# A change to a kernel

A Trainium2 kernel in raw Bass. Each change is traced through the code before it is run; then its result is given, and at the end why.

## The inputs

From the reference program:

~~~python
kernel_name = 'mk_xattn_ffn_d1_seqx_r2_b9f7f2'
~~~

The reference program's inputs, by name, type and shape:

~~~text
x: float32 [2, 2048, 512]
ctx_1024: float32 [2, 128, 512]
mask_Bx1xS2_bk0: bool [2, 1, 128]
L0_xattn_W_Q: float32 [512, 512]
L0_xattn_W_K: float32 [512, 512]
L0_xattn_W_V: float32 [512, 512]
L0_xattn_W_O: float32 [512, 512]
L0_ffn_weight: float32 [512, 512]
L0_ffn_bias: float32 [512]
~~~

## The kernel

This version passes the check below. Parts that the changes do not touch are left out, as marked.

~~~python
from contextlib import ExitStack
import numpy as np
import concourse.bass as bass
from concourse import mybir
F32 = mybir.dt.float32
F32R = mybir.dt.float32r
U8 = mybir.dt.uint8
U32 = mybir.dt.uint32
ALU = mybir.AluOpType
ACT = mybir.ActivationFunctionType
AX_X = mybir.AxisListType.X
P = 128
HEADS = 16
QBLOCK = 32
FP6_MAX = 7.5
EPS_LN = 1e-5
EPS_SCALE = 1e-30
EXP_MASK = 0x7F800000
MAGIC = 1.5 * 2.0 ** 20
TIE = 1.5 * 2.0 ** -22
MASKED = -30000.0
def attention_ffn(nc, x, ctx, mask, w_q, w_k, w_v, w_o, w_f, bias, out):
    B, S, D = x.shape
    NKEY = ctx.shape[1]
    assert NKEY == P and D == 512 and B == 2
    KC = D // P
    DH = D // HEADS
    HPC = P // DH
    TILES = 4
    TOK = TILES * P
    BLOCKS = B * S // TOK
    SCALE = 1.0 / float(np.sqrt(np.float32(DH)))
    VW = DH + 1
    NB = D // QBLOCK
    STACK = 3 * DH + 1
    Q_BANK = (1, 0, 0, 1)
    WO_BANK = (0, 1, 0, 1)
    FF_BANK = (0, 1, 0, 1)
# ... lines 39 to 41 left out
    with ExitStack() as es:
        def sb(name, shape, dt=F32):
            return es.enter_context(nc.sbuf_tensor(name, shape, dt))
        def sem(name):
            return es.enter_context(nc.semaphore(name))
        wq = [sb(f"wq_{s}", [P, KC, D], F32R) for s in ("hi", "lo")]
        wo = [sb(f"wo_{s}", [P, KC, D], F32R) for s in ("hi", "lo")]
        wf = [sb(f"wf_{s}", [P, KC, D], F32R) for s in ("hi", "lo")]
# ... lines 50 to 54 left out
        x_in = sb("x_in", [P, TILES, D])
        xn = sb("xn", [P, 2, D])
        xnT = [sb(f"xnT_{s}", [P, KC, TOK], F32R) for s in ("hi", "lo")]
        qT = [sb(f"qT_{s}", [P, KC, TOK], F32R) for s in ("hi", "lo")]
# ... lines 59 to 61 left out
        probs = sb("probs", [P, 2 * HPC, TOK])
        rsum = sb("rsum", [P, 2, 2 * HPC])
        attn = sb("attn", [P, TILES, D])
        attnT = [sb(f"attnT_{s}", [P, KC, P], F32R) for s in ("hi", "lo")]
        x_res = sb("x_res", [P, 2, D])
        x1 = sb("x1", [P, TILES, D])
        xq = sb("xq", [P, D])
        tq = sb("tq", [P, D])
        mg = sb("mg", [P, D])
        xd = sb("xd", [P, D])
        xdT = [sb(f"xdT_{s}", [P, KC, P], F32R) for s in ("hi", "lo")]
        stats = sb("stats", [P, 2, TILES, 6])
        mv = sb("mv", [P, 2, TILES, 2])
        veps = sb("veps", [P, 2, TILES])
        rstd = sb("rstd", [P, 2, TILES])
        mhalf = sb("mhalf", [P, TILES])
        amax = sb("amax", [P, NB])
        scl = sb("scl", [P, NB])
        rscl = sb("rscl", [P, NB])
        m_row = sb("m_row", [P, B, P], U8)
        m_col = sb("m_col", [P, B], U8)
        w_kv = probs
        w_stage = attn
        ctx_sb = xn
        ctxT = x1[:, B:2 * B, :]
        kT = attnT
        m_rowf = x1[:, 0, P:2 * P]
        v_rowf = x1[:, 0, 2 * P:3 * P]
        pick = x1[:, 0:B, 0:P]
# ... lines 91 to 94 left out
        bank = [es.enter_context(nc.psum_tensor(f"bank{i}", [P, 512], F32)) for i in range(8)]
        bank_tf = bank[0]
        bank_tb = bank[1]
        bank_g = bank[2:4]
        bank_s = bank[4:6]
        bank_m = bank[6:8]
        def banks4(b):
            return b[:].rearrange("p (k t) -> p k t", k=KC)
        mask_in = sem("mask_in")
# ... lines 104 to 115 left out
        ctxT_full = sem("ctxT_full")
# ... lines 117 to 127 left out
        x_full = sem("x_full")
        f_stat = sem("f_stat")
        f_var = sem("f_var")
        f_rstd = sem("f_rstd")
        xn_ready = sem("xn_ready")
        t1_full = sem("t1_full")
        xnT_hi = sem("xnT_hi")
        xnT_ready = sem("xnT_ready")
# ... lines 136 to 150 left out
        attnT_hi = sem("attnT_hi")
        attnT_ready = sem("attnT_ready")
        x_res_full = [sem(f"x_res_full{i}") for i in range(2)]
        wo_full = sem("wo_full")
        x1_ready = sem("x1_ready")
        b_stat = sem("b_stat")
        b_var = sem("b_var")
        b_rstd = sem("b_rstd")
        x1b_ready = sem("x1b_ready")
        xq_ready = sem("xq_ready")
        amax_ready = sem("amax_ready")
        scl_ready = sem("scl_ready")
        rscl_ready = sem("rscl_ready")
        tq_ready = sem("tq_ready")
# ... lines 165 to 168 left out
        xd_ready = sem("xd_ready")
# ... lines 170 to 174 left out
        stored = [sem(f"stored{i}") for i in range(TILES)]
        block = es.enter_context(nc.Block())
        ORDER = [
            "f load", "o t2 2", "o nrm 0", "b mx 3 0", "o wo 2", "o rnd 0", "o nrm 1", "o t2 3", "b mx 0 1",
            "o wo 3", "o t3 0", "o rnd 1", "o nrm 2", "b mx 1 1", "o ff 0", "b mx 2 1", "f ln", "o t3 1",
            "o rnd 2", "o nrm 3", "b mx 3 1", "o ff 1", "b mt", "f t1 0", "o t3 2", "o rnd 3", "f t1 1", "f t1 2",
            "f t1 3", "o ff 2", "f q 0", "b st 0", "o t3 3", "b st 1", "f q 1", "b st 2", "b pv 0", "b st 3",
            "o ff 3", "b st 4", "b pv 1", "b st 5", "f q 2", "b st 6", "b pv 2", "b st 7", "f q 3", "b pv 3",
            "f mx 0 0", "b t2 0", "f mx 1 0", "b wo 0", "b t2 1", "f mx 2 0", "b wo 1",
        ]
        def run(eng, stages, weights=None):
            def step(fb, bb, ob):
                for stage in ORDER:
                    side, what, *i = stage.split()
                    blk = {"f": fb, "b": bb, "o": ob}[side]
                    if blk is not None and what in stages:
                        stages[what](*blk, *map(int, i))
            step((0, 0, 0), None, None)
            if weights:
                weights()
            step((1, 0, 1), (0, 0, 0), None)
            with eng.Fori(0, BLOCKS // 2 - 1) as n:
                step((2 * n + 2, n + 1, 0), (2 * n + 1, n, 1), (2 * n, n, 0))
                step((2 * n + 3, n + 1, 1), (2 * n + 2, n + 1, 0), (2 * n + 1, n, 1))
            last = BLOCKS // 2 - 1
            step(None, (BLOCKS - 1, last, 1), (BLOCKS - 2, last, 0))
            step(None, None, (BLOCKS - 1, last, 1))
        def last_block(b):
            return isinstance(b, int) and b == BLOCKS - 1
        def wait_apart(eng, begun, *waits):
            waits = [(on, v if isinstance(v, int) else eng.to_reg(v)) for on, v in waits]
            eng.wait_ge(begun, 1)
            for on, v in waits:
                eng.wait_ge(on, v)
        @block.sync
        def _(sp):
            for b in range(B):
                sp.dma_start(m_col[:, b:b + 1], mask[b].rearrange("o k -> k o")).then_inc(mask_in, 16)
                sp.dma_start(m_row[:, b, :], mask[b].to_broadcast([P, P])).then_inc(mask_in, 16)
            for b in range(B):
                sp.dma_start(ctx_sb[:, b, :], ctx[b]).then_inc(ctx_in, 16)
            for i, w in enumerate((w_k, w_v)):
                sp.dma_start(w_kv[:, i * KC:(i + 1) * KC, :], w.rearrange("(k p) n -> p k n", p=P)).then_inc(wkv_in, 16)
            sp.dma_start(w_stage[:], w_q.rearrange("(k p) n -> p k n", p=P)).then_inc(wq_in, 16)
            sp.dma_start(bias_all[:], bias.rearrange("(o n) -> o n", o=1).to_broadcast([P, D])).then_inc(bias_in, 16)
            def load(b, n, bt):
                if isinstance(b, int) and b == 0:
                    sp.dma_start(x_in[:], x_blk[n, bt]).then_inc(x_full, 16)
                    for kb in range(B):
                        sp.wait_ge(k_lo, KC * (kb + 1))
                        for r, part in enumerate((0, 0, 1)):
                            for j in range(HPC):
                                sp.dma_start(k_stack[r * DH:(r + 1) * DH, kb, j:HEADS:HPC, :].bitcast(F32),
                                             kT[part][j * DH:(j + 1) * DH, :, :].bitcast(F32)).then_inc(k_stacked, 16)
                    return
                wait_apart(sp, x_full, (xn_ready, TILES * b))
                sp.dma_start(x_in[:], x_blk[n, bt]).then_inc(x_full, 16)
            def q(b, n, bt, c):
                if c % 2 == 0:
                    return
                st_done = HEADS * b - (HEADS // 2 if c == 1 else 0)
                wait_apart(sp, x_full, (qT_ready, KC * b + c + 1), *([] if isinstance(b, int) and b == 0 else
                                                                     [(st_full, st_done)]))
                for r, part in enumerate((0, 1, 0)):
                    for j in range(HPC):
                        sp.dma_start(q_stack[r * DH:(r + 1) * DH, (c - 1) * HPC + j:(c + 1) * HPC:HPC, :].bitcast(F32),
                                     qT[part][j * DH:(j + 1) * DH, c - 1:c + 1, :].bitcast(F32)).then_inc(
                                         q_stacked[c // 2], 16)
            def mt(b, n, bt):
                wait_apart(sp, x_full, (negmax_ready, b + 1))
                sp.dma_start(q_stack[3 * DH:STACK, :, :].bitcast(F32), neg_max[:, :].bitcast(F32)).then_inc(max_stacked, 16)
            def res(b, n, bt, i):
                wait_apart(sp, x_full, (x1_ready, TILES * b + i - 1 if i > 1 else TILES * b))
                sp.dma_start(x_res[:, i % 2, :], x_tile[n, bt, i]).then_inc(x_res_full[i % 2], 16)
            def pv(b, n, bt, g):
                if g < 2:
                    res(b, n, bt, g)
            def t2(b, n, bt, i):
                if i > 1:
                    res(b, n, bt, i)
            def ff(b, n, bt, i):
                wait_apart(sp, x_full, (o_ready, TILES * b + i + 1))
                sp.dma_start(out_tile[n, bt, i], x1[:, i, :]).then_inc(stored[i], 16)
            def weights():
                sp.wait_ge(w_lo, 1)
                sp.dma_start(w_stage[:], w_o.rearrange("(k p) n -> p k n", p=P)).then_inc(wo_in, 16)
                sp.wait_ge(w_lo, 2)
                sp.dma_start(w_stage[:], w_f.rearrange("(i p) n -> p i n", p=P)).then_inc(wf_in, 16)
            run(sp, {"load": load, "q": q, "mt": mt, "pv": pv, "t2": t2, "ff": ff}, weights)
            for i in range(TILES):
                sp.wait_ge(stored[i], 16 * BLOCKS)
        @block.gpsimd
        def _(pool):
            nc.gpsimd.memset(ident[:], 0.0).then_inc(const_raw, 1)
            nc.gpsimd.memset(upper[:], 1.0).then_inc(const_raw, 1)
            nc.gpsimd.memset(mhalf[:], -0.5).then_inc(const_raw, 1)
            pool.wait_ge(const_raw, 3)
            nc.gpsimd.memset(k_stack[3 * DH:STACK].bitcast(F32), 1.0).then_inc(const_raw, 1)
            pool.wait_ge(const_raw, 4)
            nc.gpsimd.memset(v_ones[:, :, :, DH:VW], 1.0).then_inc(const_raw, 1)
            pool.wait_ge(const_raw, 5)
            nc.gpsimd.affine_select(out=ident[:], in_=ident[:], compare_op=ALU.not_equal, fill=1.0, base=0,
                                    pattern=[[-1, P]], channel_multiplier=1).then_inc(const_ready, 1)
            nc.gpsimd.affine_select(out=upper[:], in_=upper[:], compare_op=ALU.is_gt, fill=0.0, base=0,
                                    pattern=[[1, P]], channel_multiplier=-1).then_inc(const_ready, 1)
            def per_block(t, v):
                return v[:].rearrange("p (n o) -> p n o", o=1).to_broadcast([P, NB, QBLOCK])
            def blocks(t):
                return t[:].rearrange("p (n e) -> p n e", e=QBLOCK)
            def over_scales(m):
                pool.wait_ge(rscl_ready, m + 1)
                pool.wait_ge(xd_ready, m)
                nc.gpsimd.tensor_tensor(blocks(tq), blocks(xq), per_block(tq, rscl), ALU.mult).then_inc(tq_ready, 1)
            def times_scales(m):
                pool.wait_ge(sum_ready, m + 1)
                nc.gpsimd.tensor_tensor(tq[:], tq[:], mg[:], ALU.subtract).then_inc(grid_ready, 1)
                pool.wait_ge(grid_ready, m + 1)
                pool.wait_ge(t3_full, m)
                nc.gpsimd.tensor_tensor(blocks(xd), blocks(tq), per_block(tq, scl), ALU.mult).then_inc(xd_ready, 1)
            def ln(b, n, bt):
                pool.wait_ge(f_var, b + 1)
                nc.gpsimd.tensor_tensor(rstd[:, 0, :], veps[:, 0, :], mhalf[:], ALU.pow).then_inc(f_rstd, 1)
            def wo_(b, n, bt, i):
                pool.wait_ge(b_var, TILES * b + i + 1)
                nc.gpsimd.tensor_tensor(rstd[:, 1, i:i + 1], veps[:, 1, i:i + 1], mhalf[:, 0:1],
                                        ALU.pow).then_inc(b_rstd, 1)
            def nrm(b, n, bt, i):
                over_scales(TILES * b + i + KC)
                nc.gpsimd.tensor_tensor(x1[:, i, :], x1[:, i, :], bias_all[:], ALU.add).then_inc(x1b_ready, 1)
            def rnd(b, n, bt, i):
                times_scales(TILES * b + i + KC)
            def weights():
                for i in range(KC):
                    over_scales(i)
                    times_scales(i)
                pool.wait_ge(bias_in, 16)
            run(pool, {"ln": ln, "wo": wo_, "nrm": nrm, "rnd": rnd}, weights)
        @block.scalar
        def _(act):
            def copy(dst, src, ready, scale=1.0):
                nc.scalar.activation(dst, src, ACT.Copy, scale=scale).then_inc(ready, 1)
            for b in range(B):
                for c in range(KC):
                    act.wait_ge(k_full, KC * b + c + 1)
                    if b and c == 0:
                        act.wait_ge(k_stacked, 16 * 3 * HPC)
                    copy(kT[0][:, c, :], bank_g[c % 2][:, 0:P], k_hi)
            act.wait_ge(wq_in, 16)
            copy(wq[0][:], w_stage[:], w_hi)
            def t1(b, n, bt, i):
                act.wait_ge(q_full, KC * b)
                act.wait_ge(t1_full, TILES * b + i + 1)
                copy(xnT[0][:, :, i * P:(i + 1) * P], banks4(bank_tf), xnT_hi)
            def q(b, n, bt, c):
                act.wait_ge(q_stacked[c // 2], 16 * 3 * HPC * b)
                act.wait_ge(q_full, KC * b + c + 1)
                copy(qT[0][:, c, :], bank_g[Q_BANK[c]][:], qT_hi)
            def mt(b, n, bt):
                act.wait_ge(max_stacked, 16 * b)
                act.wait_ge(mt_full, b + 1)
                copy(neg_max[:, :], bank_tf[0:HEADS, :], negmax_ready, scale=-1.0)
            def st(b, n, bt, pair):
                g = 2 * pair // HPC
                act.wait_ge(pv_full, 2 * (KC * b + g - 1) if g > 1 else 2 * KC * b)
                for h in range(2 * pair, 2 * pair + 2):
                    act.wait_ge(st_full, HEADS * b + h + 1)
                    nc.scalar.activation(probs[:, h % (2 * HPC), :], bank_s[h % 2][:], ACT.Exp,
                                         bias=mask_bias[:, bt:bt + 1], scale=SCALE).then_inc(probs_ready, 1)
            def t2(b, n, bt, i):
                act.wait_ge(wo_full, TILES * b + i)
                act.wait_ge(t2_full, TILES * b + i + 1)
                copy(attnT[0][:], banks4(bank_tf), attnT_hi)
            def t3(b, n, bt, i):
                act.wait_ge(ff_full, TILES * b + i)
                act.wait_ge(t3_full, TILES * b + i + 1 + KC)
                copy(xdT[0][:], banks4(bank_tb), xdT_hi)
            def weights():
                act.wait_ge(wo_in, 16)
                copy(wo[0][:], w_stage[:], w_hi)
                for i in range(KC):
                    act.wait_ge(t3_full, i + 1)
                    copy(wf[0][:, :, i * P:(i + 1) * P], banks4(bank_tb), xdT_hi)
            run(act, {"t1": t1, "q": q, "mt": mt, "st": st, "t2": t2, "t3": t3}, weights)
        @block.vector
        def _(dve):
            def lo(dst, src, hi_part, ready):
                nc.vector.tensor_tensor(dst, src, hi_part.bitcast(F32), ALU.subtract).then_inc(ready, 1)
            step_count = [0]
            def mask_chain(ins):
                step_count[0] += 1
                ins.then_inc(mask_step, 1)
                dve.wait_ge(mask_step, step_count[0])
            dve.wait_ge(mask_in, 16 * 2 * B)
            mask_chain(nc.vector.tensor_copy(m_colf[:], m_col[:]))
            mask_chain(nc.vector.tensor_scalar(mask_bias[:], m_colf[:], MASKED, None, ALU.mult))
            nc.vector.tensor_scalar(v_colf[:], m_colf[:], -1.0, 1.0, ALU.mult, ALU.add).then_inc(valid_ready, 1)
            dve.wait_ge(before_full, 1)
            mask_chain(nc.vector.tensor_scalar(first[:], bank_g[0][:, 0:B], 0.0, None, ALU.is_equal))
# ... lines 373 to 380 left out
            for b in range(B):
                dve.wait_ge(ctxT_full, b + 1)
                nc.vector.tensor_copy(ctxT[:, b, :], bank_m[b][:]).then_inc(ctxT_ready, 1)
            for b in range(B):
# ... lines 385 to 389 left out
                                      bank_s[b][:].rearrange("p (h d) -> p h d", d=DH)).then_inc(v_ready, 1)
            dve.wait_ge(w_hi, 1)
            lo(wq[1][:], w_stage[:], wq[0][:], w_lo)
            def scales(m):
                nc.vector.tensor_reduce(amax[:], xq[:].rearrange("p (n e) -> p n e", e=QBLOCK), AX_X, ALU.max,
                                        apply_absolute_value=True).then_inc(amax_ready, 1)
                dve.wait_ge(amax_ready, m + 1)
                dve.wait_ge(xd_ready, m)
                nc.vector.tensor_scalar(scl[:], amax[:], 1.0 / FP6_MAX, EPS_SCALE, ALU.mult,
                                        ALU.max).then_inc(scl_ready, 1)
                dve.wait_ge(scl_ready, m + 1)
                nc.vector.reciprocal(rscl[:], scl[:]).then_inc(rscl_ready, 1)
            def round_to_grid(m):
                dve.wait_ge(tq_ready, m + 1)
                nc.vector.tensor_scalar(mg[:].bitcast(U32), tq[:].bitcast(U32), EXP_MASK, None,
                                        ALU.bitwise_and).then_inc(exp_ready, 1)
                dve.wait_ge(exp_ready, m + 1)
                nc.vector.tensor_scalar(mg[:], mg[:], 1.0, MAGIC, ALU.max, ALU.mult).then_inc(mg_ready, 1)
                dve.wait_ge(mg_ready, m + 1)
                nc.vector.scalar_tensor_tensor(tq[:], tq[:], -TIE, mg[:], ALU.add, ALU.add).then_inc(sum_ready, 1)
            def normalise(b, i):
                dve.wait_ge(t1_full, TILES * b + i - 1 if i > 1 else TILES * b)
                nc.vector.tensor_scalar(xn[:, i % 2, :], x_in[:, i, :], mv[:, 0, i, 0:1], rstd[:, 0, i:i + 1],
                                        ALU.subtract, ALU.mult).then_inc(xn_ready, 1)
            def ln(b, n, bt):
                if isinstance(b, int) and b == 0:
                    dve.wait_ge(ctxT_full, B)
                dve.wait_ge(x_full, 16 * (b + 1))
                for i in range(TILES):
                    nc.vector.bn_stats(stats[:, 0, i, :], x_in[:, i, :]).then_inc(f_stat, 1)
                wait_apart(dve, x_full, (f_stat, 2 * TILES * b + TILES))
                for i in range(TILES):
                    nc.vector.bn_aggr(mv[:, 0, i, :], stats[:, 0, i, :]).then_inc(f_stat, 1)
                dve.wait_ge(f_stat, 2 * TILES * (b + 1))
                nc.vector.tensor_scalar(veps[:, 0, :], mv[:, 0, :, 1], EPS_LN, None, ALU.add).then_inc(f_var, 1)
                dve.wait_ge(f_rstd, b + 1)
                normalise(b, 0)
                normalise(b, 1)
            def t1(b, n, bt, i):
                dve.wait_ge(xnT_hi, TILES * b + i + 1)
                lo(xnT[1][:, :, i * P:(i + 1) * P], banks4(bank_tf), xnT[0][:, :, i * P:(i + 1) * P], xnT_ready)
                if i + 2 < TILES:
                    normalise(b, i + 2)
            def q(b, n, bt, c):
                dve.wait_ge(qT_hi, KC * b + c + 1)
                lo(qT[1][:, c, :], bank_g[Q_BANK[c]][:], qT[0][:, c, :], qT_ready)
            def mx(b, n, bt, i, half):
                for g in range(2 * half, 2 * half + 2):
                    dve.wait_ge(mx_full, 2 * (2 * TILES * b + TILES * half + i) + g % 2 + 1)
                    nc.vector.tensor_reduce(row_max[:, i, g * HPC:(g + 1) * HPC],
                                            bank_s[g % 2][:].rearrange("p (h k) -> p h k", k=P), AX_X,
                                            ALU.max).then_inc(mx_ready, 1)
            def pv(b, n, bt, g):
                if g == 0:
                    dve.wait_ge(t2_full, TILES * b)
                for pair in range(2):
                    u = 2 * (KC * b + g) + pair
                    dve.wait_ge(pv_full, u + 1)
                    got = bank_m[pair][:, 0:2 * HPC * VW].rearrange("p (h w) -> p h w", w=VW)
                    nc.vector.reciprocal(rsum[:, pair, :], got[:, :, DH]).then_inc(rsum_ready, 1)
                    dve.wait_ge(rsum_ready, u + 1)
                    nc.vector.tensor_tensor(
                        attn[:, 2 * pair:2 * pair + 2, g * P:(g + 1) * P].rearrange("p i (h d) -> p i h d", d=DH),
                        got[:, :, 0:DH].rearrange("p (i h) d -> p i h d", i=2),
                        rsum[:, pair, :].rearrange("p (i h o) -> p i h o", i=2, o=1).to_broadcast([P, 2, HPC, DH]),
                        ALU.mult).then_inc(attn_ready, 1)
            def t2(b, n, bt, i):
                dve.wait_ge(attnT_hi, TILES * b + i + 1)
                lo(attnT[1][:], banks4(bank_tf), attnT[0][:], attnT_ready)
            def wo_(b, n, bt, i):
                t = TILES * b + i
                dve.wait_ge(x_res_full[i % 2], 16 * (2 * b + i // 2 + 1))
                dve.wait_ge(stored[i], 16 * b)
                dve.wait_ge(wo_full, t + 1)
                nc.vector.tensor_tensor(x1[:, i, :], bank_g[WO_BANK[i]][:], x_res[:, i % 2, :], ALU.add).then_inc(x1_ready, 1)
                dve.wait_ge(x1_ready, t + 1)
                nc.vector.bn_stats(stats[:, 1, i, :], x1[:, i, :]).then_inc(b_stat, 1)
                wait_apart(dve, x_full, (b_stat, 2 * t + 1))
                nc.vector.bn_aggr(mv[:, 1, i, :], stats[:, 1, i, :]).then_inc(b_stat, 1)
                dve.wait_ge(b_stat, 2 * t + 2)
                nc.vector.tensor_scalar(veps[:, 1, i:i + 1], mv[:, 1, i, 1:2], EPS_LN, None, ALU.add).then_inc(b_var, 1)
            def nrm(b, n, bt, i):
                t = TILES * b + i
                dve.wait_ge(b_rstd, t + 1)
                dve.wait_ge(tq_ready, t + KC)
                nc.vector.tensor_scalar(xq[:], x1[:, i, :], mv[:, 1, i, 0:1], rstd[:, 1, i:i + 1], ALU.subtract,
                                        ALU.mult).then_inc(xq_ready, 1)
                dve.wait_ge(xq_ready, t + 1)
                scales(t + KC)
            def rnd(b, n, bt, i):
                round_to_grid(TILES * b + i + KC)
            def t3(b, n, bt, i):
                dve.wait_ge(xdT_hi, TILES * b + i + KC + 1)
                lo(xdT[1][:], banks4(bank_tb), xdT[0][:], xdT_ready)
            def ff(b, n, bt, i):
                t = TILES * b + i
                dve.wait_ge(x1b_ready, t + 1)
                dve.wait_ge(ff_full, t + 1)
                nc.vector.tensor_tensor(x1[:, i, :], bank_g[FF_BANK[i]][:], x1[:, i, :],
                                        ALU.add).then_inc(o_ready, 1)
            def weights():
                dve.wait_ge(w_hi, 2)
                lo(wo[1][:], w_stage[:], wo[0][:], w_lo)
                dve.wait_ge(wf_in, 16)
                for i in range(KC):
                    dve.wait_ge(tq_ready, i)
                    nc.vector.tensor_copy(xq[:], w_stage[:, i, :]).then_inc(wf_row, 1)
                    dve.wait_ge(wf_row, i + 1)
                    scales(i)
                    round_to_grid(i)
                    dve.wait_ge(xdT_hi, i + 1)
                    lo(wf[1][:, :, i * P:(i + 1) * P], banks4(bank_tb), wf[0][:, :, i * P:(i + 1) * P], xdT_ready)
            run(dve, {"ln": ln, "t1": t1, "q": q, "mx": mx, "pv": pv, "t2": t2, "wo": wo_, "nrm": nrm, "rnd": rnd,
                      "t3": t3, "ff": ff}, weights)
        @block.tensor
        def _(pe):
            def transpose4(dst, src):
                for k in range(KC):
                    last = nc.tensor.transpose(dst[:, k * P:(k + 1) * P], src[:, k * P:(k + 1) * P], ident[:])
                return last
            def product(dst, lhs, rhs):
                terms = [(k, a, c) for k in range(KC) for a, c in ((0, 0), (0, 1), (1, 0))]
                for n, (k, a, c) in enumerate(terms):
                    last = nc.tensor.matmul(dst, lhs(a, k), rhs(c, k), start=n == 0, stop=n == len(terms) - 1)
                return last
            pe.wait_ge(const_ready, 2)
            pe.wait_ge(valid_ready, 1)
            nc.tensor.matmul(bank_g[0][:, 0:B], upper[:], v_colf[:], start=True, stop=True).then_inc(before_full, 1)
            pe.wait_ge(ctx_in, 16 * B)
            for b in range(B):
                pe.wait_ge(pick_ready, b + 1)
                for k in range(KC):
                    last = nc.tensor.matmul(bank_m[b][:, k * P:(k + 1) * P], ctx_sb[:, b, k * P:(k + 1) * P],
                                            pick[:, b, :], start=True, stop=True)
                last.then_inc(ctxT_full, 1)
            pe.wait_ge(wkv_in, 16 * 2)
            for b in range(B):
# ... lines 527 to 538 left out
            def t1(b, n, bt, i):
                pe.wait_ge(xn_ready, TILES * b + i + 1)
                if i == 0:
                    pe.wait_ge(negmax_ready, b)
                else:
                    pe.wait_ge(xnT_ready, TILES * b + i)
                transpose4(bank_tf, xn[:, i % 2, :]).then_inc(t1_full, 1)
            def q(b, n, bt, c):
                if c == 0:
                    pe.wait_ge(xnT_ready, TILES * (b + 1))
                    if isinstance(b, int) and b == 0:
                        pe.wait_ge(w_lo, 1)
                        pe.wait_ge(k_lo, KC * B)
                if c == 2:
                    pe.wait_ge(qT_ready, KC * b + 2)
                elif not isinstance(b, int):
                    pe.wait_ge(o_ready, TILES * b + (2, 3, 0, 4)[c] - 2 * TILES)
                elif c == 3:
                    pe.wait_ge(qT_ready, KC * b + 1)
                product(bank_g[Q_BANK[c]][:], lambda a, k: wq[a][:, k, c * P:(c + 1) * P],
                        lambda a, k: xnT[a][:, k, :]).then_inc(q_full, 1)
            def mx(b, n, bt, i, half):
                if i == 0:
                    pe.wait_ge(q_stacked[half], 16 * 3 * HPC * (b + 1))
                    if half == 0 and isinstance(b, int) and b < B:
                        pe.wait_ge(k_stacked, 16 * 3 * HPC * B)
                for g in range(2 * half, 2 * half + 2):
                    if i == 0 and g < 2:
                        if isinstance(b, int) and b == 0:
                            pe.wait_ge(v_ready, B)
                        else:
                            pe.wait_ge(probs_ready, HEADS * b)
                    else:
                        pe.wait_ge(mx_ready, 2 * (2 * TILES * b + TILES * half + i) + g % 2 - 1)
                    for j in range(HPC):
                        h = g * HPC + j
                        last = nc.tensor.matmul(bank_s[g % 2][:, j * P:(j + 1) * P],
                                                q_stack[0:3 * DH, h, i * P:(i + 1) * P],
                                                k_stack[0:3 * DH, bt, h, :], start=True, stop=True)
                    last.then_inc(mx_full, 1)
            def mt(b, n, bt):
                pe.wait_ge(mx_ready, KC * TILES * (b + 1))
                pe.wait_ge(attnT_ready, TILES * b)
                for i in range(TILES):
                    last = nc.tensor.transpose(bank_tf[0:HEADS, i * P:(i + 1) * P], row_max[:, i, :], ident[:])
                last.then_inc(mt_full, 1)
            def st(b, n, bt, pair):
                if pair == 0:
                    pe.wait_ge(max_stacked, 16 * (b + 1))
                for h in range(2 * pair, 2 * pair + 2):
                    pe.wait_ge(probs_ready, HEADS * b + h - 1 if h > 1 else HEADS * b)
                    nc.tensor.matmul(bank_s[h % 2][:], k_stack[0:STACK, bt, h, :], q_stack[0:STACK, h, :],
                                     start=True, stop=True).then_inc(st_full, 1)
            def pv(b, n, bt, g):
                pe.wait_ge(probs_ready, HEADS * b + (g + 1) * HPC)
                for pair in range(2):
                    if not (isinstance(b, int) and b == 0 and g == 0):
                        pe.wait_ge(attn_ready, 2 * (KC * b + g) + pair - 1)
                    for i in range(2):
                        for j in range(HPC):
                            h, at = g * HPC + j, (i * HPC + j) * VW
                            last = nc.tensor.matmul(bank_m[pair][:, at:at + VW],
                                                    probs[:, h % (2 * HPC), (2 * pair + i) * P:(2 * pair + i + 1) * P],
                                                    v_ones[:, bt, h, :], start=True, stop=True)
                    last.then_inc(pv_full, 1)
            def t2(b, n, bt, i):
                if i == 0:
                    pe.wait_ge(attn_ready, 2 * KC * (b + 1))
                    if not last_block(b):
                        pe.wait_ge(xnT_ready, TILES * (b + 2))
                else:
                    pe.wait_ge(attnT_ready, TILES * b + i)
                transpose4(bank_tf, attn[:, i, :]).then_inc(t2_full, 1)
            def wo_(b, n, bt, i):
                pe.wait_ge(attnT_ready, TILES * b + i + 1)
                if i > 1:
                    pe.wait_ge(x1_ready, TILES * b + i - 1)
                elif last_block(b):
                    pe.wait_ge(o_ready, TILES * b)
                else:
                    pe.wait_ge(qT_ready, KC * (b + 1) + i + 3)
                product(bank_g[WO_BANK[i]][:], lambda a, k: attnT[a][:, k, :], lambda a, k: wo[a][:, k, :]).then_inc(
                    wo_full, 1)
            def t3(b, n, bt, i):
                pe.wait_ge(xd_ready, KC + TILES * b + i + 1)
                pe.wait_ge(xdT_ready, KC + TILES * b + i)
                transpose4(bank_tb, xd).then_inc(t3_full, 1)
            def ff(b, n, bt, i):
                pe.wait_ge(xdT_ready, KC + TILES * b + i + 1)
                if i < 2:
                    pe.wait_ge(x1_ready, TILES * b + i + 3)
                elif i == 2:
                    pe.wait_ge(o_ready, TILES * b + 1)
                elif isinstance(b, int) and b > BLOCKS - 3:
                    pe.wait_ge(o_ready, TILES * b + 2)
                else:
                    pe.wait_ge(qT_ready, KC * (b + 2) + 1)
                product(bank_g[FF_BANK[i]][:], lambda a, k: xdT[a][:, k, :], lambda a, k: wf[a][:, k, :]).then_inc(
                    ff_full, 1)
            def weights():
                for i in range(KC):
                    pe.wait_ge(xd_ready, i + 1)
                    pe.wait_ge(xdT_ready, i)
                    transpose4(bank_tb, xd).then_inc(t3_full, 1)
                pe.wait_ge(v_ready, B)
            run(pe, {"t1": t1, "q": q, "mx": mx, "mt": mt, "st": st, "pv": pv, "t2": t2, "wo": wo_, "t3": t3,
                     "ff": ff}, weights)
_INS = ["x", "ctx_1024", "mask_Bx1xS2_bk0", "L0_xattn_W_Q", "L0_xattn_W_K", "L0_xattn_W_V", "L0_xattn_W_O",
        "L0_ffn_weight", "L0_ffn_bias"]
def kernel(**inputs):
# ... lines 649 to 652 left out
    for name in _INS:
        a = np.ascontiguousarray(inputs[name])
        arrays[f"in_{name}"] = a
        args.append(nc.dram_tensor(f"in_{name}", a.shape, mybir.dt.from_np(a.dtype), kind="ExternalInput").ap())
    out = nc.dram_tensor("out_x", args[0].shape, F32, kind="ExternalOutput").ap()
# ... lines 658 to 661 left out
~~~

## The check

Each version is built for the chip and then run in the instruction-level simulator with its race detector on. The run must end, and the outputs must be finite and agree with the reference within bounds. A version can fail by a data race, a semaphore race, a deadlock, NaN or inf, wrong values, a read of memory that it has not written, or a refusal by the build. The simulator fills memory that was never written with NaN and refuses most reads of bytes that still belong to an earlier tile.

## Change 1, to the kernel above

~~~diff
--- before.py
+++ after.py
@@ -62,7 +62,7 @@
         probs = sb("probs", [P, 2 * HPC, TOK])
         rsum = sb("rsum", [P, 2, 2 * HPC])
         attn = sb("attn", [P, TILES, D])
-        attnT = [sb(f"attnT_{s}", [P, KC, P], F32R) for s in ("hi", "lo")]
+        attnT = [sb(f"attnT_{s}", [P, 2, KC, P], F32R) for s in ("hi", "lo")]
         x_res = sb("x_res", [P, 2, D])
         x1 = sb("x1", [P, TILES, D])
         xq = sb("xq", [P, D])
@@ -73,18 +73,20 @@
         stats = sb("stats", [P, 2, TILES, 6])
         mv = sb("mv", [P, 2, TILES, 2])
         veps = sb("veps", [P, 2, TILES])
+        nmean = sb("nmean", [P, 2, TILES])
         rstd = sb("rstd", [P, 2, TILES])
+        shift = sb("shift", [P, 2, TILES])
         mhalf = sb("mhalf", [P, TILES])
         amax = sb("amax", [P, NB])
-        scl = sb("scl", [P, NB])
-        rscl = sb("rscl", [P, NB])
+        scl = sb("scl", [P, 2, NB])
+        rscl = sb("rscl", [P, 2, NB])
         m_row = sb("m_row", [P, B, P], U8)
         m_col = sb("m_col", [P, B], U8)
         w_kv = probs
         w_stage = attn
         ctx_sb = xn
         ctxT = x1[:, B:2 * B, :]
-        kT = attnT
+        kT = [t[:, 0] for t in attnT]
         m_rowf = x1[:, 0, P:2 * P]
         v_rowf = x1[:, 0, 2 * P:3 * P]
         pick = x1[:, 0:B, 0:P]
@@ -129,6 +131,7 @@
         f_stat = sem("f_stat")
         f_var = sem("f_var")
         f_rstd = sem("f_rstd")
+        f_shift = sem("f_shift")
         xn_ready = sem("xn_ready")
         t1_full = sem("t1_full")
         xnT_hi = sem("xnT_hi")
@@ -156,6 +159,7 @@
         b_stat = sem("b_stat")
         b_var = sem("b_var")
         b_rstd = sem("b_rstd")
+        b_shift = sem("b_shift")
         x1b_ready = sem("x1b_ready")
         xq_ready = sem("xq_ready")
         amax_ready = sem("amax_ready")
@@ -175,12 +179,17 @@
         stored = [sem(f"stored{i}") for i in range(TILES)]
         block = es.enter_context(nc.Block())
         ORDER = [
-            "f load", "o t2 2", "o nrm 0", "b mx 3 0", "o wo 2", "o rnd 0", "o nrm 1", "o t2 3", "b mx 0 1",
-            "o wo 3", "o t3 0", "o rnd 1", "o nrm 2", "b mx 1 1", "o ff 0", "b mx 2 1", "f ln", "o t3 1",
-            "o rnd 2", "o nrm 3", "b mx 3 1", "o ff 1", "b mt", "f t1 0", "o t3 2", "o rnd 3", "f t1 1", "f t1 2",
-            "f t1 3", "o ff 2", "f q 0", "b st 0", "o t3 3", "b st 1", "f q 1", "b st 2", "b pv 0", "b st 3",
-            "o ff 3", "b st 4", "b pv 1", "b st 5", "f q 2", "b st 6", "b pv 2", "b st 7", "f q 3", "b pv 3",
-            "f mx 0 0", "b t2 0", "f mx 1 0", "b wo 0", "b t2 1", "f mx 2 0", "b wo 1",
+            "o t2 2", "f load", "b mr 2 0", "o x1 0", "o t2l 2", "b mx 3 0", "o sc 0", "o wo 2", "b mr 3 0",
+            "o t2 3", "o x1 1", "o t2l 3", "o rnd 0", "b mx 0 1", "o sc 1", "o wo 3", "b mr 0 1", "o bi 0",
+            "o x1 2", "o t3 0", "o t3l 0", "o rnd 1", "b mx 1 1", "o bi 1", "o ff 0", "o sc 2", "o x1 3", "b mr 1 1",
+            "b mx 2 1", "o t3 1", "o t3l 1", "o rnd 2", "f ln", "o ff 1", "o sc 3", "o bi 2", "b mr 2 1",
+            "b mx 3 1", "o out 0", "f xn 0", "f xn 1", "b mr 3 1", "f t1 0", "o t3 2", "f t1l 0", "o rnd 3",
+            "b mt", "o t3l 2", "f xn 2", "f t1 1", "f t1l 1", "o out 1", "f xn 3", "o bi 3", "f t1 2", "f t1l 2",
+            "o ff 2", "f t1 3", "f t1l 3", "f q 0", "b st 0", "f ql 0", "o t3 3", "o t3l 3", "b st 1", "o out 2",
+            "f q 1", "f ql 1", "b st 2", "b pv 0", "b av 0", "b st 3", "o ff 3", "b st 4", "b pv 1", "o out 3",
+            "b av 1", "b st 5", "f q 2", "f ql 2", "b st 6", "b pv 2", "b av 2", "b st 7", "f q 3", "b pv 3",
+            "f ql 3", "b av 3", "f mx 0 0", "b t2 0", "b t2l 0", "f mr 0 0", "f mx 1 0", "b t2 1", "b wo 0",
+            "b t2l 1", "f mr 1 0", "f mx 2 0", "b wo 1",
         ]
         def run(eng, stages, weights=None):
             def step(fb, bb, ob):
@@ -252,7 +261,7 @@
             def t2(b, n, bt, i):
                 if i > 1:
                     res(b, n, bt, i)
-            def ff(b, n, bt, i):
+            def store(b, n, bt, i):
                 wait_apart(sp, x_full, (o_ready, TILES * b + i + 1))
                 sp.dma_start(out_tile[n, bt, i], x1[:, i, :]).then_inc(stored[i], 16)
             def weights():
@@ -260,7 +269,7 @@
                 sp.dma_start(w_stage[:], w_o.rearrange("(k p) n -> p k n", p=P)).then_inc(wo_in, 16)
                 sp.wait_ge(w_lo, 2)
                 sp.dma_start(w_stage[:], w_f.rearrange("(i p) n -> p i n", p=P)).then_inc(wf_in, 16)
-            run(sp, {"load": load, "q": q, "mt": mt, "pv": pv, "t2": t2, "ff": ff}, weights)
+            run(sp, {"load": load, "q": q, "mt": mt, "pv": pv, "t2": t2, "out": store}, weights)
             for i in range(TILES):
                 sp.wait_ge(stored[i], 16 * BLOCKS)
         @block.gpsimd
@@ -277,38 +286,46 @@
                                     pattern=[[-1, P]], channel_multiplier=1).then_inc(const_ready, 1)
             nc.gpsimd.affine_select(out=upper[:], in_=upper[:], compare_op=ALU.is_gt, fill=0.0, base=0,
                                     pattern=[[1, P]], channel_multiplier=-1).then_inc(const_ready, 1)
-            def per_block(t, v):
-                return v[:].rearrange("p (n o) -> p n o", o=1).to_broadcast([P, NB, QBLOCK])
+            def per_block(v):
+                return v.rearrange("p (n o) -> p n o", o=1).to_broadcast([P, NB, QBLOCK])
             def blocks(t):
                 return t[:].rearrange("p (n e) -> p n e", e=QBLOCK)
-            def over_scales(m):
+            def over_scales(m, m0):
                 pool.wait_ge(rscl_ready, m + 1)
                 pool.wait_ge(xd_ready, m)
-                nc.gpsimd.tensor_tensor(blocks(tq), blocks(xq), per_block(tq, rscl), ALU.mult).then_inc(tq_ready, 1)
-            def times_scales(m):
+                nc.gpsimd.tensor_tensor(blocks(tq), blocks(xq), per_block(rscl[:, m0 % 2, :]), ALU.mult).then_inc(
+                    tq_ready, 1)
+            def times_scales(m, m0):
                 pool.wait_ge(sum_ready, m + 1)
                 nc.gpsimd.tensor_tensor(tq[:], tq[:], mg[:], ALU.subtract).then_inc(grid_ready, 1)
                 pool.wait_ge(grid_ready, m + 1)
                 pool.wait_ge(t3_full, m)
-                nc.gpsimd.tensor_tensor(blocks(xd), blocks(tq), per_block(tq, scl), ALU.mult).then_inc(xd_ready, 1)
+                nc.gpsimd.tensor_tensor(blocks(xd), blocks(tq), per_block(scl[:, m0 % 2, :]), ALU.mult).then_inc(
+                    xd_ready, 1)
             def ln(b, n, bt):
-                pool.wait_ge(f_var, b + 1)
+                pool.wait_ge(f_var, 2 * (b + 1))
                 nc.gpsimd.tensor_tensor(rstd[:, 0, :], veps[:, 0, :], mhalf[:], ALU.pow).then_inc(f_rstd, 1)
-            def wo_(b, n, bt, i):
-                pool.wait_ge(b_var, TILES * b + i + 1)
-                nc.gpsimd.tensor_tensor(rstd[:, 1, i:i + 1], veps[:, 1, i:i + 1], mhalf[:, 0:1],
-                                        ALU.pow).then_inc(b_rstd, 1)
-            def nrm(b, n, bt, i):
-                over_scales(TILES * b + i + KC)
+                pool.wait_ge(f_rstd, b + 1)
+                nc.gpsimd.tensor_tensor(shift[:, 0, :], nmean[:, 0, :], rstd[:, 0, :], ALU.mult).then_inc(f_shift, 1)
+            def x1_(b, n, bt, i):
+                at = (slice(None), 1, slice(i, i + 1))
+                pool.wait_ge(b_var, 2 * (TILES * b + i + 1))
+                nc.gpsimd.tensor_tensor(rstd[at], veps[at], mhalf[:, 0:1], ALU.pow).then_inc(b_rstd, 1)
+                pool.wait_ge(b_rstd, TILES * b + i + 1)
+                nc.gpsimd.tensor_tensor(shift[at], nmean[at], rstd[at], ALU.mult).then_inc(b_shift, 1)
+            def sc(b, n, bt, i):
+                over_scales(TILES * b + i + KC, i)
+            def rnd(b, n, bt, i):
+                times_scales(TILES * b + i + KC, i)
+            def bi(b, n, bt, i):
+                pool.wait_ge(xq_ready, TILES * b + i + 1)
                 nc.gpsimd.tensor_tensor(x1[:, i, :], x1[:, i, :], bias_all[:], ALU.add).then_inc(x1b_ready, 1)
-            def rnd(b, n, bt, i):
-                times_scales(TILES * b + i + KC)
             def weights():
                 for i in range(KC):
-                    over_scales(i)
-                    times_scales(i)
+                    over_scales(i, i)
+                    times_scales(i, i)
                 pool.wait_ge(bias_in, 16)
-            run(pool, {"ln": ln, "wo": wo_, "nrm": nrm, "rnd": rnd}, weights)
+            run(pool, {"ln": ln, "x1": x1_, "sc": sc, "rnd": rnd, "bi": bi}, weights)
         @block.scalar
         def _(act):
             def copy(dst, src, ready, scale=1.0):
@@ -321,6 +338,19 @@
                     copy(kT[0][:, c, :], bank_g[c % 2][:, 0:P], k_hi)
             act.wait_ge(wq_in, 16)
             copy(wq[0][:], w_stage[:], w_hi)
+            def normalise(dst, src, half, i, ready):
+                nc.scalar.activation(dst, src, ACT.Identity, bias=shift[:, half, i:i + 1],
+                                     scale=rstd[:, half, i:i + 1]).then_inc(ready, 1)
+            def xn_(b, n, bt, i):
+                if isinstance(b, int) and b == 0 and i == 0:
+                    act.wait_ge(ctxT_full, B)
+                act.wait_ge(t1_full, TILES * b + i - 1 if i > 1 else TILES * b)
+                act.wait_ge(f_shift, b + 1)
+                normalise(xn[:, i % 2, :], x_in[:, i, :], 0, i, xn_ready)
+            def sc(b, n, bt, i):
+                act.wait_ge(tq_ready, TILES * b + i + KC)
+                act.wait_ge(b_shift, TILES * b + i + 1)
+                normalise(xq[:], x1[:, i, :], 1, i, xq_ready)
             def t1(b, n, bt, i):
                 act.wait_ge(q_full, KC * b)
                 act.wait_ge(t1_full, TILES * b + i + 1)
@@ -341,9 +371,9 @@
                     nc.scalar.activation(probs[:, h % (2 * HPC), :], bank_s[h % 2][:], ACT.Exp,
                                          bias=mask_bias[:, bt:bt + 1], scale=SCALE).then_inc(probs_ready, 1)
             def t2(b, n, bt, i):
-                act.wait_ge(wo_full, TILES * b + i)
+                act.wait_ge(wo_full, TILES * b + i - 1 if i > 1 else TILES * b)
                 act.wait_ge(t2_full, TILES * b + i + 1)
-                copy(attnT[0][:], banks4(bank_tf), attnT_hi)
+                copy(attnT[0][:, i % 2], banks4(bank_tf), attnT_hi)
             def t3(b, n, bt, i):
                 act.wait_ge(ff_full, TILES * b + i)
                 act.wait_ge(t3_full, TILES * b + i + 1 + KC)
@@ -354,7 +384,7 @@
                 for i in range(KC):
                     act.wait_ge(t3_full, i + 1)
                     copy(wf[0][:, :, i * P:(i + 1) * P], banks4(bank_tb), xdT_hi)
-            run(act, {"t1": t1, "q": q, "mt": mt, "st": st, "t2": t2, "t3": t3}, weights)
+            run(act, {"xn": xn_, "t1": t1, "q": q, "mt": mt, "st": st, "t2": t2, "sc": sc, "t3": t3}, weights)
         @block.vector
         def _(dve):
             def lo(dst, src, hi_part, ready):
@@ -390,15 +420,16 @@
                                       bank_s[b][:].rearrange("p (h d) -> p h d", d=DH)).then_inc(v_ready, 1)
             dve.wait_ge(w_hi, 1)
             lo(wq[1][:], w_stage[:], wq[0][:], w_lo)
-            def scales(m):
+            def scales(m, m0):
                 nc.vector.tensor_reduce(amax[:], xq[:].rearrange("p (n e) -> p n e", e=QBLOCK), AX_X, ALU.max,
                                         apply_absolute_value=True).then_inc(amax_ready, 1)
                 dve.wait_ge(amax_ready, m + 1)
-                dve.wait_ge(xd_ready, m)
-                nc.vector.tensor_scalar(scl[:], amax[:], 1.0 / FP6_MAX, EPS_SCALE, ALU.mult,
+                if not (isinstance(m, int) and m < 2):
+                    dve.wait_ge(xd_ready, m - 1)
+                nc.vector.tensor_scalar(scl[:, m0 % 2, :], amax[:], 1.0 / FP6_MAX, EPS_SCALE, ALU.mult,
                                         ALU.max).then_inc(scl_ready, 1)
                 dve.wait_ge(scl_ready, m + 1)
-                nc.vector.reciprocal(rscl[:], scl[:]).then_inc(rscl_ready, 1)
+                nc.vector.reciprocal(rscl[:, m0 % 2, :], scl[:, m0 % 2, :]).then_inc(rscl_ready, 1)
             def round_to_grid(m):
                 dve.wait_ge(tq_ready, m + 1)
                 nc.vector.tensor_scalar(mg[:].bitcast(U32), tq[:].bitcast(U32), EXP_MASK, None,
@@ -407,39 +438,29 @@
                 nc.vector.tensor_scalar(mg[:], mg[:], 1.0, MAGIC, ALU.max, ALU.mult).then_inc(mg_ready, 1)
                 dve.wait_ge(mg_ready, m + 1)
                 nc.vector.scalar_tensor_tensor(tq[:], tq[:], -TIE, mg[:], ALU.add, ALU.add).then_inc(sum_ready, 1)
-            def normalise(b, i):
-                dve.wait_ge(t1_full, TILES * b + i - 1 if i > 1 else TILES * b)
-                nc.vector.tensor_scalar(xn[:, i % 2, :], x_in[:, i, :], mv[:, 0, i, 0:1], rstd[:, 0, i:i + 1],
-                                        ALU.subtract, ALU.mult).then_inc(xn_ready, 1)
             def ln(b, n, bt):
-                if isinstance(b, int) and b == 0:
-                    dve.wait_ge(ctxT_full, B)
                 dve.wait_ge(x_full, 16 * (b + 1))
                 for i in range(TILES):
                     nc.vector.bn_stats(stats[:, 0, i, :], x_in[:, i, :]).then_inc(f_stat, 1)
-                wait_apart(dve, x_full, (f_stat, 2 * TILES * b + TILES))
+                wait_apart(dve, x_full, (xn_ready, TILES * b), (f_stat, 2 * TILES * b + TILES))
                 for i in range(TILES):
                     nc.vector.bn_aggr(mv[:, 0, i, :], stats[:, 0, i, :]).then_inc(f_stat, 1)
                 dve.wait_ge(f_stat, 2 * TILES * (b + 1))
                 nc.vector.tensor_scalar(veps[:, 0, :], mv[:, 0, :, 1], EPS_LN, None, ALU.add).then_inc(f_var, 1)
-                dve.wait_ge(f_rstd, b + 1)
-                normalise(b, 0)
-                normalise(b, 1)
-            def t1(b, n, bt, i):
+                nc.vector.tensor_scalar(nmean[:, 0, :], mv[:, 0, :, 0], -1.0, None, ALU.mult).then_inc(f_var, 1)
+            def t1l(b, n, bt, i):
                 dve.wait_ge(xnT_hi, TILES * b + i + 1)
                 lo(xnT[1][:, :, i * P:(i + 1) * P], banks4(bank_tf), xnT[0][:, :, i * P:(i + 1) * P], xnT_ready)
-                if i + 2 < TILES:
-                    normalise(b, i + 2)
-            def q(b, n, bt, c):
+            def ql(b, n, bt, c):
                 dve.wait_ge(qT_hi, KC * b + c + 1)
                 lo(qT[1][:, c, :], bank_g[Q_BANK[c]][:], qT[0][:, c, :], qT_ready)
-            def mx(b, n, bt, i, half):
+            def mr(b, n, bt, i, half):
                 for g in range(2 * half, 2 * half + 2):
                     dve.wait_ge(mx_full, 2 * (2 * TILES * b + TILES * half + i) + g % 2 + 1)
                     nc.vector.tensor_reduce(row_max[:, i, g * HPC:(g + 1) * HPC],
                                             bank_s[g % 2][:].rearrange("p (h k) -> p h k", k=P), AX_X,
                                             ALU.max).then_inc(mx_ready, 1)
-            def pv(b, n, bt, g):
+            def av(b, n, bt, g):
                 if g == 0:
                     dve.wait_ge(t2_full, TILES * b)
                 for pair in range(2):
@@ -453,10 +474,10 @@
                         got[:, :, 0:DH].rearrange("p (i h) d -> p i h d", i=2),
                         rsum[:, pair, :].rearrange("p (i h o) -> p i h o", i=2, o=1).to_broadcast([P, 2, HPC, DH]),
                         ALU.mult).then_inc(attn_ready, 1)
-            def t2(b, n, bt, i):
+            def t2l(b, n, bt, i):
                 dve.wait_ge(attnT_hi, TILES * b + i + 1)
-                lo(attnT[1][:], banks4(bank_tf), attnT[0][:], attnT_ready)
-            def wo_(b, n, bt, i):
+                lo(attnT[1][:, i % 2], banks4(bank_tf), attnT[0][:, i % 2], attnT_ready)
+            def x1_(b, n, bt, i):
                 t = TILES * b + i
                 dve.wait_ge(x_res_full[i % 2], 16 * (2 * b + i // 2 + 1))
                 dve.wait_ge(stored[i], 16 * b)
@@ -468,20 +489,16 @@
                 nc.vector.bn_aggr(mv[:, 1, i, :], stats[:, 1, i, :]).then_inc(b_stat, 1)
                 dve.wait_ge(b_stat, 2 * t + 2)
                 nc.vector.tensor_scalar(veps[:, 1, i:i + 1], mv[:, 1, i, 1:2], EPS_LN, None, ALU.add).then_inc(b_var, 1)
-            def nrm(b, n, bt, i):
-                t = TILES * b + i
-                dve.wait_ge(b_rstd, t + 1)
-                dve.wait_ge(tq_ready, t + KC)
-                nc.vector.tensor_scalar(xq[:], x1[:, i, :], mv[:, 1, i, 0:1], rstd[:, 1, i:i + 1], ALU.subtract,
-                                        ALU.mult).then_inc(xq_ready, 1)
-                dve.wait_ge(xq_ready, t + 1)
-                scales(t + KC)
+                nc.vector.tensor_scalar(nmean[:, 1, i:i + 1], mv[:, 1, i, 0:1], -1.0, None, ALU.mult).then_inc(b_var, 1)
+            def sc(b, n, bt, i):
+                dve.wait_ge(xq_ready, TILES * b + i + 1)
+                scales(TILES * b + i + KC, i)
             def rnd(b, n, bt, i):
                 round_to_grid(TILES * b + i + KC)
-            def t3(b, n, bt, i):
+            def t3l(b, n, bt, i):
                 dve.wait_ge(xdT_hi, TILES * b + i + KC + 1)
                 lo(xdT[1][:], banks4(bank_tb), xdT[0][:], xdT_ready)
-            def ff(b, n, bt, i):
+            def out_(b, n, bt, i):
                 t = TILES * b + i
                 dve.wait_ge(x1b_ready, t + 1)
                 dve.wait_ge(ff_full, t + 1)
@@ -495,12 +512,12 @@
                     dve.wait_ge(tq_ready, i)
                     nc.vector.tensor_copy(xq[:], w_stage[:, i, :]).then_inc(wf_row, 1)
                     dve.wait_ge(wf_row, i + 1)
-                    scales(i)
+                    scales(i, i)
                     round_to_grid(i)
                     dve.wait_ge(xdT_hi, i + 1)
                     lo(wf[1][:, :, i * P:(i + 1) * P], banks4(bank_tb), wf[0][:, :, i * P:(i + 1) * P], xdT_ready)
-            run(dve, {"ln": ln, "t1": t1, "q": q, "mx": mx, "pv": pv, "t2": t2, "wo": wo_, "nrm": nrm, "rnd": rnd,
-                      "t3": t3, "ff": ff}, weights)
+            run(dve, {"ln": ln, "t1l": t1l, "ql": ql, "mr": mr, "av": av, "t2l": t2l, "x1": x1_, "sc": sc,
+                      "rnd": rnd, "t3l": t3l, "out": out_}, weights)
         @block.tensor
         def _(pe):
             def transpose4(dst, src):
@@ -617,7 +634,7 @@
                     pe.wait_ge(o_ready, TILES * b)
                 else:
                     pe.wait_ge(qT_ready, KC * (b + 1) + i + 3)
-                product(bank_g[WO_BANK[i]][:], lambda a, k: attnT[a][:, k, :], lambda a, k: wo[a][:, k, :]).then_inc(
+                product(bank_g[WO_BANK[i]][:], lambda a, k: attnT[a][:, i % 2, k, :], lambda a, k: wo[a][:, k, :]).then_inc(
                     wo_full, 1)
             def t3(b, n, bt, i):
                 pe.wait_ge(xd_ready, KC + TILES * b + i + 1)
~~~

### Trace

1. Hunks in order.
- `attnT` becomes `[P, 2, KC, P]`, two slots; `nmean` and `shift` are new; `scl` and `rscl` get two slots; `kT` becomes slot 0 of `attnT`.
- New semaphores are `f_shift` and `b_shift`.
- `ORDER` is rewritten. PE stages and DVE stages get separate names (`t1`/`t1l`, `q`/`ql`, `mx`/`mr`, `pv`/`av`, `t2`/`t2l`, `t3`/`t3l`, `ff`/`out`, `wo`/`x1`), and `xn`, `sc`, `bi` are added.
- SP: the store moves from stage `ff` to `out`.
- Pool: scale slots are indexed `m0 % 2`; `ln` and `x1_` also compute `shift`; `bi` is split from `nrm`.
- ACT: it now runs both normalisations with `ACT.Identity`; `attnT[0]` is written at slot `i % 2`; the `wo_full` wait is relaxed.
- DVE: `scales` waits on `xd_ready, m - 1`; `normalise` is removed; `nmean` is added; `ln` gains an `xn_ready` wait.
- PE: `wo_` reads slot `i % 2`. PE's `t1` and `mt` have no hunk.

2. Declarations. `attnT` grows by 2 × 2048 bytes per partition, and the other additions come to about 200 bytes. The shapes of `k_stack`, `q_stack`, `v_ones` and others are left out, so the total cannot be formed. `kT[0][:, c, :]` is `[P, P]` in slot 0, and the SP copies take `kT[part][j * DH:(j + 1) * DH, :, :]`, `[32, KC, P]`. The shapes agree with the earlier use.

3. Is the new normalisation legal and ordered? ACTIVATE computes func(scale * in + bias), and the Trainium skill's ScalarE page allows per-partition pointer operands for both. With `shift = -mean * rstd` the result is `(x - mean) * rstd`.
Block 0: DVE raises `f_var` to 2 (`veps`, `nmean`). Pool waits for 2, writes `rstd`, waits `f_rstd` 1, then writes `shift` and raises `f_shift` to 1. ACT waits `f_shift` 1.
For block 1, DVE waits `xn_ready` 4 before it overwrites `mv`, `veps` or `nmean`. All four ACT reads of `shift` precede that count, so Pool's rewrite also follows them. This closes by `wait_apart(dve, x_full, (xn_ready, TILES * b), ...)`.

4. `xn` overlays `ctx_sb`. The removed DVE wait on `ctxT_full, B` reappears on ACT in `xn_` for `b == 0 and i == 0`. Slot reuse: `xn 2` waits `t1_full` 1 and `xn 3` waits `t1_full` 2, so PE's read of each slot is finished. These close.

5. Weight preparation, `scales(m, m0)`. For m = 0 and 1 no wait is needed, as slots 0 and 1 are fresh. For m = 2, `xd_ready` 1 means that Pool has finished with `scl` and `rscl` slot 0. For m = 3 it is 2. `amax` is read by the `tensor_scalar` that raises `scl_ready`, and DVE waits for that within each call. For the main tiles m = 4 + t, and `i % 2` equals `(t + 4) % 2`, since TILES is 4. No collision appears.

6. `attnT` slots. ACT tile 2 waits `wo_full` at 4b + 1, so `wo 0` has finished reading slot 0; tile 3 waits 4b + 2. At tile 0 it waits 4b, at tile 1 also 4b: all previous products are done. DVE writes the lo part only after `attnT_hi` for that tile, so it inherits the wait. PE reads slot `i % 2` after `attnT_ready` 4b + i + 1. Consistent.

7. The order of the users of `bank_tf` on PE. Before, the list had `"b mt", "f t1 0"`. Now it reads `"f t1 0", "o t3 2", "f t1l 0", "o rnd 3", "b mt", "o t3l 2"`. Does the unchanged PE `t1` permit this? Its lines are `if i == 0: pe.wait_ge(negmax_ready, b)`, with b the front block.

8. Run by step.
First call, `step((0, 0, 0), None, None)`: only `f` stages run. `t1 0` waits `negmax_ready` 0, which passes at once. PE goes on through `q 0..3`, `mx 0 0`, `mx 1 0`, `mx 2 0`, then `weights()`.
Second call, `step((1, 0, 1), (0, 0, 0), None)`: PE meets `b mx 3 0`, `b mx 0 1`, `b mx 1 1`, `b mx 2 1`, `b mx 3 1`, then `f t1 0` with b = 1. It waits `xn_ready` 5, then `negmax_ready` 1.

9. Who raises `negmax_ready` to 1? In the printed code only ACT's `mt`: `act.wait_ge(mt_full, b + 1)`, then `copy(neg_max[:, :], bank_tf[0:HEADS, :], negmax_ready, scale=-1.0)`. For block 0 that needs `mt_full` 1. `mt_full` is raised by `last.then_inc(mt_full, 1)` in PE's `mt` for block 0. That stage is the `b mt` of this same second call, behind `f t1 0` in PE's program. PE's sequencer waits at `t1 0` and never reaches `mt`.

10. Can another engine free it? ACT in the second call does `xn 0`, `xn 1`, then `t1 0`, which waits `t1_full` 5 (block 0 left it at 4); the fifth increment is the transpose PE is holding. DVE finishes `ln` and the `mr` stages through `mr 3 1`, then stops at `t1l 0` on `xnT_hi` 5, which ACT cannot supply. SP performs the load and stops at `mt` on `negmax_ready` 1. Pool's `ln` supplies only `f_shift`. None of these raises `negmax_ready`. The cycle is PE `t1 0` → ACT `mt` → PE `mt` → PE `t1 0`, independent of timing.

11. Does anything in left-out code change this? Left-out lines 527 to 538 are PE setup before the stages, and the other gaps are declarations or DVE setup. The ACT, PE and DVE stage bodies are printed in full. The first step did not call `mt`, since its back block is `None`.

12. Remaining places. The later `out` stores, `bi` after `xq_ready`, and `b_shift` belong to `o` stages, first reached in the loop after the second step, so they lie beyond the stop. In the second step before the stop, `mr` follows `mx` with the same `mx_full` counts as before, and `mx 3 0` waits on `mx_ready` values that `mr 2 0` reaches first on DVE.

13. Weighing. Steps 3 to 6 found no earlier race in block 0 or the weights. The finding of step 9 is certain on every schedule: `t1 0` of block 1 requires the negated maxima of block 0, whose transpose PE issues after it. The forecast is a hang in the second step, with the unformed space total as a small competing risk.

Verdict before the run: it deadlocks (chance of passing: 3 in 100).

### Result

The version deadlocked.

~~~text
DeadlockException: Deadlock detected!
simulate(): machine quiescent with 22 timeline(s) still parked — deadlock:
  core 0 I-126: parked on SemWait { wait: SyncWait { sync_type: semaphore, id: 142, ant_name: Some("negmax_ready"), wait_mode: sem_ge_imm, wait_value: Some(1), wait_reg: None }, receive_overhead_ns: 0 }
  core 0 I-1643: parked on SemWait { wait: SyncWait { sync_type: semaphore, id: 132, ant_name: Some("xnT_hi"), wait_mode: sem_ge_imm, wait_value: Some(5), wait_reg: None }, receive_overhead_ns: 7 }
  core 0 I-3019: parked on SemWait { wait: SyncWait { sync_type: semaphore, id: 142, ant_name: Some("negmax_ready"), wait_mode: sem_ge_imm, wait_value: Some(1), wait_reg: None }, receive_overhead_ns: 29 }
[cut]
~~~

## Trying a fix

Steps 8 to 10 found it: I-126 and I-3019 are parked on `negmax_ready` 1, I-1643 on `xnT_hi` 5; the rest is cut. The new `ORDER` lines place `"b mt"` behind `"f t1 0"`. Restoring that precedence suffices, since both PE bodies still assume it.

~~~diff
--- before.py
+++ after.py
@@ -184,6 +184,6 @@
             "o x1 2", "o t3 0", "o t3l 0", "o rnd 1", "b mx 1 1", "o bi 1", "o ff 0", "o sc 2", "o x1 3", "b mr 1 1",
             "b mx 2 1", "o t3 1", "o t3l 1", "o rnd 2", "f ln", "o ff 1", "o sc 3", "o bi 2", "b mr 2 1",
-            "b mx 3 1", "o out 0", "f xn 0", "f xn 1", "b mr 3 1", "f t1 0", "o t3 2", "f t1l 0", "o rnd 3",
-            "b mt", "o t3l 2", "f xn 2", "f t1 1", "f t1l 1", "o out 1", "f xn 3", "o bi 3", "f t1 2", "f t1l 2",
+            "b mx 3 1", "o out 0", "f xn 0", "f xn 1", "b mr 3 1", "b mt", "f t1 0", "o t3 2", "f t1l 0", "o rnd 3",
+            "o t3l 2", "f xn 2", "f t1 1", "f t1l 1", "o out 1", "f xn 3", "o bi 3", "f t1 2", "f t1l 2",
             "o ff 2", "f t1 3", "f t1l 3", "f q 0", "b st 0", "f ql 0", "o t3 3", "o t3l 3", "b st 1", "o out 2",
             "f q 1", "f ql 1", "b st 2", "b pv 0", "b av 0", "b st 3", "o ff 3", "b st 4", "b pv 1", "o out 3",
~~~

PE now issues `mt` after `mr 3 1` can supply `mx_ready`, and ACT negates the maxima before `t1 0` needs them. `bank_tf` again passes from `t2 3` to `mt` to `t1 0` under the existing waits. No count or space changes. The bank handovers and two-slot waits later in the loop also appear to close; the remaining risk is a fault there that the early stop concealed. Chance of passing: 88 in 100.

The patched version passed the check.

The run confirms that restoring `"b mt"` before `"f t1 0"` cures the deadlock and that the change's other stages pass the check; the patched version was not run on a chip. Given up is the change's placing of `"f t1 0"` and `"o t3 2"` ahead of `"b mt"` on PE and ACT; DVE and Pool run no `mt`, so their programs stay as the change made them. Keeping that placing would need other waits in PE's `t1` and `mt` in place of the present ones, which is untested.

## Why change 1 failed

The deciding rule comes from the code: an engine cannot pass a wait whose increment depends on its own later instruction. Before the change, the old `ORDER` protected these lines, because it put the transposes of the maxima ahead of the front block's first transpose. A chip would hang too (not run); the Trainium skill's page "Debugging Trainium Hangs" lists unsatisfiable semaphore waits as a cause.

The trace in hindsight. Steps 8 to 10 decided it and hold in what they say of PE, ACT, DVE and SP. Recounted, `mx 3 0` waits for `mx_ready` at 5 and 6, and `mr 2 0` brings it to 6.

Step 10's "supplies only `f_shift`" leaves out `f_rstd`, which Pool's `ln` also raises, though Pool alone waits for it. Step 11's account of the gaps leaves out lines 649 to 652 and 658 to 661, which stand under `def kernel`; what it says of the unseen lines rests on their position, but the cycle uses printed lines only.

Step 2's unformed space total is settled, since the version built and ran. The later `o` stages, left open in step 12, passed the check in the patched version. The trace named no second fault, and the run showed none.

To carry over. When a shared stage order is rearranged, take the semaphore waits of every stage, moved or not, and check that no increment they need depends, directly or through other engines, on a stage that now comes later in the waiting engine's own program; trace on until all three sides of the order have appeared, since this fault shows only in the second step.
